# A change to a kernel

A Trainium2 kernel in Tile. Each change is traced through the code before it is run; then its result is given, and at the end why.

## The inputs

The reference program's inputs, by name, type and shape:

~~~text
x: float32 [4, 256, 256]
ctx_1024: float32 [4, 4096, 256]
L0_xattn_Wq1: float32 [256, 512]
L0_xattn_Wk1: float32 [256, 512]
L0_xattn_Wv1: float32 [256, 512]
L0_xattn_Wk2: float32 [256, 512]
L0_xattn_Wv2: float32 [256, 512]
L0_xattn_Wo: float32 [512, 256]
L0_xattn_bo: float32 [256]
L0_attn_ln_w: float32 [256]
L0_attn_ln_b: float32 [256]
L0_attn_r_w1: float32 [256, 128]
L0_attn_r_b1: float32 [128]
L0_attn_r_w2: float32 [128, 1]
L0_attn_r_b2: float32 [1]
L0_attn_Wq: float32 [256, 256]
L0_attn_bq: float32 [256]
L0_attn_Wk: float32 [256, 256]
L0_attn_bk: float32 [256]
L0_attn_Wv: float32 [256, 256]
L0_attn_bv: float32 [256]
L0_attn_Wo: float32 [256, 256]
L0_attn_bo: float32 [256]
L0_attn_in_w: float32 [256, 1024]
L0_attn_conv_w: float32 [512, 4]
L0_attn_conv_b: float32 [512]
L0_attn_xproj_w: float32 [512, 48]
L0_attn_dt_w: float32 [16, 512]
L0_attn_dt_b: float32 [512]
L0_attn_A_log: float32 [512, 16]
L0_attn_Dp: float32 [512]
L0_attn_out_w: float32 [512, 256]
L0_ffn_router_w: float32 [8, 256]
L0_ffn_w_gate: float32 [8, 512, 256]
L0_ffn_w_up: float32 [8, 512, 256]
L0_ffn_w_down: float32 [8, 256, 512]
~~~

## The kernel

This version passes the check below. Parts that the changes do not touch are left out, as marked.

~~~python
from contextlib import ExitStack
import concourse.bass as bass
import concourse.tile as tile
from concourse import mybir
from concourse.masks import make_identity
from concourse._compat import with_exitstack
F32 = mybir.dt.float32
AF = mybir.ActivationFunctionType
ALU = mybir.AluOpType
AX = mybir.AxisListType
PSUM = bass.MemoryType.PSUM
P = 128
B, T, D = 4, 256, 256
S = 4096
NT = B * T // P
KD = D // P
H, HD = 8, 64
INNER = H * HD
NKEY = S + T
AH, AHD = 16, 16
KTOP = T // 4
NBOT = T - KTOP
DIN, DS, DC, DTR = 512, 16, 4, 16
NDT = DIN // P
NSS = B * NBOT
E, HID = 8, 512
# ... lines 27 to 29 left out
def bc(ap, axis, n):
    ap = ap.unsqueeze(axis)
    shape = list(ap.shape)
    shape[axis] = n
    return ap.to_broadcast(shape)
@with_exitstack
def perceiver_layer(ctx: ExitStack, tc: tile.TileContext, a: dict, out: bass.AP):
    nc = tc.nc
    const = ctx.enter_context(tc.tile_pool(name="const", bufs=1))
    resid = ctx.enter_context(tc.tile_pool(name="resid", bufs=1))
    small = ctx.enter_context(tc.tile_pool(name="small", bufs=2))
# ... lines 41 to 47 stand in the diff
    ones = const.tile([P, P], F32, name="ones")
    nc.gpsimd.memset(ones, 1.0)
# ... lines 50 to 53 left out
    def row_bc(name):
        t = const.tile([P, D], F32, name=f"{name}_bc")
# ... lines 56 to 117 left out
            st = small.tile([P, 6], F32, name="st")
# ... lines 119 to 137 left out
    def scaled(dst, src, rs, nm):
        for t in range(src.shape[1]):
            nc.scalar.activation(
                dst[:, t, :], src[:, t, :], AF.Identity, bias=nm[:, t : t + 1],
                scale=rs[:, t : t + 1],
# ... lines 143 to 147 left out
    def bank(name):
        return ps_m.tile([P, 512], F32, tag="m", name=name)
    def router(b, st):
# ... lines 151 to 155 left out
        one = small.tile([P, 2], F32, name="one")
# ... lines 157 to 162 left out
        ps = bank("psxn")
# ... lines 164 to 183 left out
        ps = bank("psh")
# ... lines 185 to 190 left out
        ps = bank("pssc")
# ... lines 192 to 216 left out
        ps = bank("psn")
# ... lines 218 to 223 left out
        nc.vector.scalar_tensor_tensor(
            out=pos, in0=ps[:, 0:2], scalar=float(NBOT), in1=low, op0=ALU.add, op1=ALU.subtract
        )
        nc.vector.tensor_tensor(pos, pos, top, ALU.mult)
        nc.vector.tensor_tensor(pos, pos, low, ALU.add)
        perm = bg.tile([P, 2, T], F32, tag="r0", name="perm")
        nc.vector.tensor_tensor(
            perm, bc(cs["posid"], 1, 2), bc(pos, 2, T), ALU.is_equal
        )
        yield 3.0, 0
        ua = st["ua"] = bg.tile([P, KD, T], F32, tag="ua", name="ua")
        ps = bank("psg")
        for c in range(KD):
            for h in range(2):
                nc.tensor.matmul(
                    ps[:, c * T : (c + 1) * T], xn2[:, h, c * P : (c + 1) * P], perm[:, h, :],
                    start=(h == 0), stop=(h == 1),
                )
        for c in range(KD):
            nc.scalar.activation(
                ua[:, c, :], ps[:, c * T : (c + 1) * T], AF.Identity,
                bias=cs["ln_b"][:, c : c + 1], scale=cs["ln_w"][:, c : c + 1],
            )
        permT = st["permT"] = bg.tile([P, 2, T], F32, tag="permT", name="permT")
        ps = bank("pspt")
        for q in range(2):
            for h in range(2):
                nc.tensor.transpose(
                    ps[:, q * T + h * P : q * T + (h + 1) * P],
                    perm[:, h, q * P : (q + 1) * P], ident,
# ... lines 254 to 263 stand in the diff
            yield 2.0, 0
        ua, dsort = st["ua"], st["dsort"]
        yield 3.0, 0
        qk = bg.tile([P, 2, KD, KTOP], F32, tag="r4", name="qk")
        ps = bank("psqk")
        for i, wt in enumerate((awq, awk)):
            for m in range(KD):
                for c in range(KD):
                    nc.tensor.matmul(
                        ps[:, (i * KD + m) * KTOP : (i * KD + m + 1) * KTOP],
                        wt[:, c, m * P : (m + 1) * P], ua[:, c, NBOT:],
                        start=(c == 0), stop=(c == KD - 1),
                    )
        for i, (bias, s) in enumerate(((cs["bqs"], AHD ** -0.5), (cs["bk"], 1.0))):
            for m in range(KD):
                nc.scalar.activation(
                    qk[:, i, m, :], ps[:, (i * KD + m) * KTOP : (i * KD + m + 1) * KTOP],
                    AF.Identity, bias=bias[:, m : m + 1], scale=s,
# ... lines 282 to 285 left out
        for m in range(KD):
            t = bg.tile([P, 8, KTOP], F32, tag=f"r{2 + m}", name=f"kbd{m}")
            nc.gpsimd.tensor_tensor(
                t, bc(qk[:, 1, m, :], 1, 8), bc(cs["hmask"], 2, KTOP), ALU.mult
# ... lines 290 to 293 left out
        ps = bank("psva")
# ... lines 295 to 308 left out
        ps = bank("psas")
# ... lines 310 to 324 left out
        ps = bank("psat")
# ... lines 326 to 332 left out
        ps = bank("psao")
        for m in range(KD):
            r = slice(m * KTOP, (m + 1) * KTOP)
# ... lines 336 to 341 left out
        nc.vector.tensor_tensor(
            oa, ps[:, : HH * AHD].rearrange("p (h d) -> p h d", d=AHD), bc(sm, 2, AHD), ALU.mult
# ... lines 344 to 346 left out
        ps = bank("psoT")
        nc.tensor.transpose(ps[:, :P], oa.rearrange("p h d -> p (h d)"), ident)
# ... lines 349 to 354 left out
        ps = bank("psad")
        for c in range(KD):
            nc.tensor.matmul(
                ps[P - KTOP :, :D], oaT[:, c, :], awo[:, c, :],
                start=(c == 0), stop=(c == KD - 1),
            )
        nc.vector.tensor_tensor(
            dsort[P - KTOP :, 1, :], ps[P - KTOP :, :D], cs["abo"][P - KTOP :, :], ALU.add
        )
# ... lines 364 to 370 stand in the diff
        zs = st["zs"] = bg.tile([P, NDT, NBOT], F32, tag="zs", name="zs")
        delta = st["delta"] = bg.tile([P, NDT, NBOT], F32, tag="delta", name="delta")
        def in_w(m):
            t = bg.tile(
                [P, 2, KD, P], F32, tag="ws" if m < 3 else "y", name="in_w",
# ... lines 376 to 382 stand in the diff
                    ],
                )
            return t
        def conv(m, xi):
            w, y = cs["conv_w"], xc[:, m, :]
            nc.gpsimd.tensor_scalar(
                out=y, in0=xi[:, 0:NBOT], scalar1=w[:, m, 0:1],
                scalar2=cs["conv_b"][:, m : m + 1], op0=ALU.mult, op1=ALU.add,
            )
            for j in range(1, DC):
                t = bg.tile([P, NBOT], F32, tag="r5", name="tap")
                nc.gpsimd.tensor_scalar(
                    out=t, in0=xi[:, j : j + NBOT], scalar1=w[:, m, j : j + 1], scalar2=None,
                    op0=ALU.mult,
                )
                nc.gpsimd.tensor_tensor(y, y, t, ALU.add)
# ... lines 399 to 404 left out
        for m in range(NDT):
            if m:
                yield 3.0, 0
            if m == 1:
                st["dt_w"] = stream(a["dt_w"], [DTR, DIN], "dt_w")
            ps = bank("psin")
# ... lines 411 to 426 left out
        ps = bank("pspr")
# ... lines 428 to 455 left out
        nc.scalar.activation(ev, ev, AF.Exp, scale=-1.0)
# ... lines 457 to 465 left out
    def ssm_scan(b, st):
        SG = 2
        xc, delta, y = st["xc"], st["delta"], st["y"]
        das, dbs, bbs, cbs = {}, {}, {}, {}
        def load(k, o):
            if k < K:
                t = bg.tile(
                    [P, SG, NBOT], F32, tag=("bb", "cb")[o], name=("bb", "cb")[o], bufs=2
                )
                nc.sync.dma_start(
                    out=t, in_=st["bcd"][o, SG * k : SG * (k + 1), :].partition_broadcast(P)
                )
                (bbs, cbs)[o][k] = t
        def make(i):
# ... lines 480 to 483 left out
            for j in range(2):
# ... lines 485 to 488 left out
                for s in range(SG):
                    nc.scalar.activation(
                        da[:, s, :], delta[:, m, :], AF.Exp,
                        scale=cs["amat"][:, m, SG * k + s : SG * k + s + 1],
                    )
                db = dbs[k, m] = bg.tile([P, SG, NBOT], F32, tag=tags[1][j], name="db")
                nc.gpsimd.tensor_tensor(db, bbs[k], bc(xc[:, m, :], 1, SG), ALU.mult)
        def scan(k, m):
            da, db = das[k, m], dbs[k, m]
# ... lines 498 to 502 left out
        def output(k, m):
            db = dbs[k, m]
# ... lines 505 to 507 left out
        K = DS // SG
# ... lines 509 to 515 left out
        for i in range(2 * K):
# ... lines 517 to 522 left out
            if h:
                load(k + 1, 1)
                load(k + 2, 0)
            make(i + 2)
    def ssm_scan_late(b, st):
        SG = 4
        K = DS // SG
        pool = late["pool"]
        xc, delta, y = st["xc"], st["delta"], st["y"]
        das, spread = {}, {}
        def load(k):
            if k < K:
                for o, name in enumerate(("bbl", "cbl")):
                    t = spread[k, o] = pool.tile([P, SG, NBOT], F32, tag=name, name=name, bufs=2)
                    nc.scalar.dma_start(
                        out=t,
                        in_=st["bcd"][o, SG * k : SG * (k + 1), :].partition_broadcast(P),
                    )
        def decay(i):
            k, m = divmod(i, NDT)
            if k < K:
                das[i] = pool.tile([P, SG, NBOT], F32, tag="dal", name="da", bufs=2)
                for s in range(SG):
                    nc.scalar.activation(
                        das[i][:, s, :], delta[:, m, :], AF.Exp,
                        scale=cs["amat"][:, m, SG * k + s : SG * k + s + 1],
# ... lines 549 to 560 stand in the diff
                    out=db[:, s, :], data0=das[i][:, s, :], data1=db[:, s, :],
# ... lines 562 to 583 stand in the diff
        for q, n in ((0, P), (1, NBOT - P)):
            for m in range(NDT):
                nc.tensor.matmul(
                    ps[:n, q * D : (q + 1) * D], zs[:, m, q * P : q * P + n],
                    ow[m // 2][:, m % 2, :], start=(m == 0), stop=(m == NDT - 1),
                )
            nc.scalar.copy(dsort[:n, q, :], ps[:n, q * D : (q + 1) * D])
        yield 2.5, 0.7
        ps = bank("psback")
        for h in range(2):
            for q in range(2):
                nc.tensor.matmul(
                    ps[:, h * D : (h + 1) * D], permT[:, q, h * P : (h + 1) * P],
# ... lines 597 to 599 left out
        nc.vector.tensor_tensor(xb, xb, ps, ALU.add)
    done = set()
    late = {}
    def routed(b):
        st = {}
# ... lines 605 to 607 left out
        start(attention(b, st))
        front = ssm_front(b, st)
# ... lines 610 to 615 stand in the diff
        done.add(b)
    now = [0.0]
    active = []
    def start(g):
        active.append([g, now[0], 0.0])
    def start_first(g):
        active.insert(0, [g, now[0], 0.0])
    def slot(budget):
        for item in list(active):
            if item[1] <= now[0] and item[2] <= budget:
                budget -= item[2]
                step(item)
    def step(item):
# ... lines 629 to 631 left out
        else:
            item[1:] = now[0] + r[0], r[1]
    QK = NKEY // 4
# ... lines 635 to 642 stand in the diff
    with ExitStack() as s1:
        ctp = s1.enter_context(tc.tile_pool(name="xctx", bufs=4))
        wk = s1.enter_context(tc.tile_pool(name="xwk", bufs=2))
        ps_s = s1.enter_context(tc.tile_pool(name="ps_s", bufs=1, space=PSUM))
        def load_weights(G, names, tag, bufs):
            hp = G % NHP
            t = wk.tile([P, len(names), KD, P], F32, tag=tag, name=tag, bufs=bufs)
            for i, name in enumerate(names):
                nc.sync.dma_start(
                    out=t[:, i],
                    in_=a[name].rearrange("(c p) m -> p c m", p=P)[:, :, hp * P : (hp + 1) * P],
                )
            return t
        def load_qk(G):
            return load_weights(G, ("wk2", "wk1", "wq1"), "wqk", 2)
        def load_v(G):
            return load_weights(G, ("wv2", "wv1"), "wv", 1)
        def load_ctx(b, g):
            t = ctp.tile([P, KD, CK], F32, tag="ctx", name="ctx")
            nc.sync.dma_start(
                out=t,
                in_=a["ctxT"][b].rearrange("(c p) k -> p c k", p=P)[:, :, g * CK : (g + 1) * CK],
            )
            return t
        wqk, wv = {0: load_qk(0)}, {}
        for b in range(B):
            nc.scalar.dma_start(
                out=x_sb[:, 2 * b : 2 * b + 2, :],
                in_=a["x"][b].rearrange("(h p) d -> p h d", p=P),
            )
        bo_bc = row_bc("xbo")
# ... lines 674 to 683 stand in the diff
            xb = x_sb[:, 2 * b : 2 * b + 2, :]
            mv = moments(xb)
# ... lines 686 to 688 left out
            nc.gpsimd.tensor_tensor(xb, xb, bc(bo_bc, 1, 2), ALU.add)
            yield
        def turn_x(b):
            x1Ts[b] = wk.tile([P, KD, T], F32, tag="x1T", name="x1T", bufs=1)
            ps = bank("psx1")
            for c in range(KD):
                for h in range(2):
                    nc.tensor.transpose(
                        ps[:, c * T + h * P : c * T + (h + 1) * P],
# ... lines 698 to 706 stand in the diff
                kts[G][:, :, k0 : k0 + n].rearrange("p q (k i) -> p q k i", i=32),
                ps.rearrange("p (k q i) -> p q k i", q=4, i=32),
            )
        def k_chunk(G, g):
            b = G // NHP
            if G not in kts:
                kts[G] = wk.tile([P, 4, QK], F32, tag="kt", name="kt")
            ct = load_ctx(b, g)
            ps = ps_m.tile([P, 512], F32, tag="m", name="psk")
            for c in range(KD):
                nc.tensor.matmul(
                    ps, wqk[G][:, 0, c, :], ct[:, c, :],
# ... lines 719 to 721 left out
        def k_self(G):
            x1T = x1Ts[G // NHP]
            if G not in kts:
                kts[G] = wk.tile([P, 4, QK], F32, tag="kt", name="kt")
            ps = ps_m.tile([P, 512], F32, tag="m", name="psks")
            for i, w in ((0, 1), (1, 2)):
                for c in range(KD):
                    nc.tensor.matmul(
                        ps[:, i * T : (i + 1) * T], wqk[G][:, w, c, :], x1T[:, c, :],
                        start=(c == 0), stop=(c == KD - 1),
                    )
            keys_out(G, SQ, ps[:, :T])
            qTs[G] = wk.tile([P, T], F32, tag="qT", name="qT")
            nc.scalar.activation(qTs[G], ps[:, T:], AF.Copy, scale=HD ** -0.5)
        def v_chunk(G, g):
            b = G // NHP
            n = 4 if g < NCH else 2
            v = wk.tile([P, n, P], F32, tag=f"v{n}", name="v", bufs=NCH if g < NCH else 1)
            ps = ps_m.tile([P, 512], F32, tag="m", name="psv")
            if g < NCH:
                ct = load_ctx(b, g)
            for i in range(n):
                for c in range(KD):
# ... lines 745 to 748 left out
                    nc.tensor.matmul(
                        ps[:, i * P : (i + 1) * P], lhsT, wv[G][:, w, c, :],
# ... lines 751 to 753 left out
                v.rearrange("p k d -> p (k d)"), ps[:, : n * P]
            )
# ... lines 756 to 770 stand in the diff
                wk.tile([P, QK], F32, tag=f"sp{j}", name=f"sp{j}") for j in range(2)
# ... lines 772 to 796 stand in the diff
            if n % 32 == 0:
                lss[b] = fin.tile([P, NHP, 8, 2], F32, tag="ls", name="ls", bufs=2)
            for j in range(2):
                nc.scalar.activation(
                    sps[n][j], sps[n][j], AF.Exp, bias=nbs[n][:, j : j + 1],
                    accum_out=lss[b][:, hp, s, j : j + 1],
                )
        def turn(n, j):
            m, i = divmod(n, 4)
            if i == 0:
                pts[m, j] = wk.tile([P, 4, QK], F32, tag=f"pt{j}", name=f"pt{j}", bufs=1)
            nc.vector.transpose(pts[m, j][:, i, :], sps[n][j])
        def values(m, j0, j1):
            if j0 == 0:
                pos[m] = ps_m.tile([P, P], F32, tag="m", name="po")
            for k in range(j0, j1):
                for j in range(2):
                    nc.tensor.matmul(
                        pos[m][j * HD : (j + 1) * HD, :],
                        vts[m // 2, k // 4][:, k % 4, j * HD : (j + 1) * HD],
                        pts[m, j][:, :, k * 32 : (k + 1) * 32],
                        start=(k == 0), stop=(k == NJ - 1),
                    )
            if j1 == NJ:
                G, half = divmod(m, 2)
                b, hp = divmod(G, NHP)
                if half == 0:
                    aos[b, hp] = fin.tile([P, T], F32, tag="ao", name="ao", bufs=NHP + 1)
                nc.scalar.copy(aos[b, hp][:, half * P : (half + 1) * P], pos[m])
                if m % 8 == 7:
                    start_first(finish_batch(b))
        def finish_batch(b):
            yield 1.0, 0.5
            ps = bank("psl")
            nc.tensor.matmul(
                ps[:32, :64], dm, lss[b].rearrange("p h s j -> p (h s j)"),
                start=True, stop=True,
            )
            rl = fin.tile([32, NHP, 8, 2], F32, tag="rl", name="rl")
            nc.vector.reciprocal(rl.rearrange("p h s j -> p (h s j)"), ps[:32, :64])
            def spread(hp):
                dg = fin.tile([32, 2, 8, 32], F32, tag="x1", name="dg")
                nc.vector.tensor_tensor(
                    dg, bc(rl[:, hp].rearrange("p s j -> p j s"), 3, 32),
                    bc(bc(dm[:32, :], 1, 8), 1, 2), ALU.mult,
# ... lines 842 to 844 left out
            for hp in range(NHP):
                yield 1.5, 0.5
                ps = bank("psr")
                for j in range(2):
                    nc.tensor.matmul(
                        ps[j * HD : (j + 1) * HD, :T], ones[:32, :HD],
# ... lines 851 to 865 left out
            nc.vector.tensor_tensor(xb, xb, ps, ALU.add)
            start(routed(b))
        with tc.manual_schedule():
# ... lines 869 to 877 left out
            wv[0] = load_v(0)
            N = 8 * NG
            for n in range(N + 2):
                G, s = divmod(n, 8)
                new, old = n < N, 1 <= n <= N
                pieces, took = [], 1.75
                if s == 5 and G + 1 < NG:
                    wv[G + 1] = load_v(G + 1)
                if s % 4 == 1:
                    m, took = n // 4 - 1, 1.95
                    if m >= 0:
                        pieces = [
                            lambda i=i: values(m, i, min(i + 9, NJ)) for i in range(0, NJ, 9)
# ... lines 891 to 893 left out
                        lambda g=g: v_chunk(G, g) for g in range(3 * s - 6, 3 * s - 3)
                    ]
                elif G + 1 < NG:
                    if s == 0:
                        wqk[G + 1] = load_qk(G + 1)
                    pieces = {
                        0: [lambda g=g: k_chunk(G + 1, g) for g in range(3)],
                        6: [lambda g=g: k_chunk(G + 1, g) for g in range(3, 6)],
                        7: [lambda: k_self(G + 1)]
                        + [lambda g=g: k_chunk(G + 1, g) for g in range(6, 8)],
                    }[s]
                def piece(i):
                    if i < len(pieces):
                        pieces[i]()
                        now[0] += took
                if new:
                    scores(n)
                    now[0] += 2.1
                if old:
                    exps(n - 1)
# ... lines 914 to 944 stand in the diff
                        turn(n - 1, 0)
                        turn(n - 1, 1)
# ... lines 947 to 954 left out
    with ExitStack() as s4, tc.manual_schedule():
# ... lines 956 to 964 stand in the diff
        late["pool"] = s4.enter_context(tc.tile_pool(name="late", bufs=1))
        def load_expert(e):
            ts = []
            for name, n, m in (("gateT", KD, HID), ("upT", KD, HID), ("downT", NHC, D)):
                t = fw.tile([P, n, m], F32, tag=name, name=name)
                view = a[name].rearrange("e (c p) m -> p e c m", p=P)
                if isinstance(e, int):
                    nc.sync.dma_start(out=t, in_=view[:, e])
                else:
                    nc.sync.dma_start(
                        out=bc(t, 1, 1), in_=view[:, bass.ds(e, 1)]
                    )
                ts.append(t)
            return ts
# ... lines 979 to 985 left out
        def ranks(lg, n, name):
            rk = fp.tile([P, n, E], F32, name=f"rk{name}")
            gt = fp.tile([P, n, E, E], F32, name=f"gt{name}")
            eq = fp.tile([P, n, E, E], F32, name=f"eq{name}")
            other, own = bc(lg, 2, E), bc(lg, 3, E)
            nc.vector.tensor_tensor(gt, other, own, ALU.is_gt)
            nc.vector.tensor_tensor(eq, other, own, ALU.is_equal)
            nc.vector.tensor_tensor(eq, eq, bc(before, 1, n), ALU.mult)
            nc.vector.tensor_tensor(gt, gt, eq, ALU.add)
            nc.vector.tensor_reduce(out=rk, in_=gt, axis=AX.X, op=ALU.add)
            return rk
        def weights_of(lg, rk, n, name):
            comb = fp.tile([P, n, E], F32, name=f"comb{name}")
            two = fp.tile([P, n, E], F32, name=f"two{name}")
# ... lines 1000 to 1003 left out
            nc.vector.tensor_reduce(out=mx, in_=lg, axis=AX.X, op=ALU.max)
            nc.vector.tensor_tensor(comb, lg, bc(mx, 2, E), ALU.subtract)
            nc.scalar.activation(comb, comb, AF.Exp)
            nc.vector.tensor_tensor(comb, comb, two, ALU.mult)
            sm = fp.tile([P, n], F32, name=f"fsm{name}")
            nc.vector.tensor_reduce(out=sm, in_=comb, axis=AX.X, op=ALU.add)
            nc.vector.reciprocal(sm, sm)
            nc.vector.tensor_scalar_mul(sm, sm, 0.5)
            nc.vector.tensor_tensor(comb, comb, bc(sm, 2, E), ALU.mult)
            return comb, two
# ... lines 1014 to 1020 stand in the diff
                            ps[:, (2 * c + j) * P : (2 * c + j + 1) * P],
                            x4[:, t + j, c * P : (c + 1) * P], ident,
                        )
                nc.scalar.copy(
                    x4T[:, :, t * P : (t + 2) * P], ps.rearrange("p (c i) -> p c i", c=KD)
                )
# ... lines 1027 to 1033 stand in the diff
                        ps[:, t * E : (t + 1) * E], x4T[:, c, t * P : (t + 1) * P],
                        routerT[:, c, :], start=(c == 0), stop=(c == KD - 1),
                    )
            nc.vector.tensor_copy(lg.rearrange("p t e -> p (t e)"), ps[:, : n * E])
            return lg
        def gated(pg, pu, out, n):
            sg = fk.tile([P, 512], F32, name="sg")
            nc.scalar.activation(sg[:, :n], pg[:, :n], AF.Tanh, scale=0.5)
            nc.vector.scalar_tensor_tensor(
                out=sg[:, :n], in0=sg[:, :n], scalar=1.0, in1=pg[:, :n],
# ... lines 1044 to 1049 stand in the diff
            layernorm(x4[:, :4, :], x_sb[:, :4, :])
            yield 1.0
# ... lines 1052 to 1054 left out
            x4d = dram.tile([n * P, D], F32, name="x4d", bufs=1)
# ... lines 1056 to 1063 left out
            yield 2.0
            prev = fp.tile([P, n + 1, E], F32, name="prev")
# ... lines 1066 to 1072 stand in the diff
            )
            nc.tensor.matmul(
# ... lines 1075 to 1078 left out
            full = fp.tile([P, E, n], F32, name="full")
            nblk = fp.tile([P, E], F32, name="nblk")
            nc.vector.tensor_tensor(full, bc(num, 2, n), bc(i128, 1, E), ALU.is_gt)
            nc.vector.tensor_reduce(out=nblk, in_=full, axis=AX.X, op=ALU.add)
            bb = fp.tile([P, E, E], F32, name="bbe")
            sb = fp.tile([P, E], F32, name="sbe")
            nc.vector.tensor_tensor(bb, before, bc(nblk, 1, E), ALU.mult)
            nc.vector.tensor_reduce(out=sb, in_=bb, axis=AX.X, op=ALU.add)
            end = fp.tile([P, E], F32, name="ende")
            nc.vector.tensor_tensor(end, sb, nblk, ALU.add)
            past = fp.tile([1, NB, E], F32, name="past")
            nc.vector.tensor_tensor(
                past, bc(end[:1], 1, NB), bc(iblk[:1], 2, E), ALU.is_le
            )
            eb = fp.tile([1, NB], F32, name="eb")
            nc.vector.tensor_reduce(out=eb, in_=past, axis=AX.X, op=ALU.add)
            ebi = fp.tile([1, NB], I32, name="ebi")
            nc.vector.tensor_scalar(
                out=ebi, in0=eb, scalar1=float(E - 1), scalar2=None, op0=ALU.min
            )
            weights = {}
            def load(j):
                if j < NB:
                    e = nc.values_load(
                        ebi[0:1, j : j + 1], engines=[mybir.EngineType.SP],
                        min_val=0, max_val=E - 1,
                    )
                    weights[j] = load_expert(e)
# ... lines 1107 to 1109 left out
            slot = fp.tile([P, n, E], F32, name="slot")
# ... lines 1111 to 1114 left out
            mine = fp.tile([P, 2, n, E], F32, name="mine")
            sl = fp.tile([P, 2, n], F32, name="sl")
            wt = fp.tile([P, 2, n], F32, name="wt")
            for dst, src in ((sl, slot), (wt, comb)):
                for k in range(2):
                    nc.vector.scalar_tensor_tensor(
                        out=mine[:, k], in0=rk, scalar=float(k), in1=src,
                        op0=ALU.is_equal, op1=ALU.mult,
                    )
                nc.vector.tensor_reduce(out=dst, in_=mine, axis=AX.X, op=ALU.add)
# ... lines 1125 to 1127 left out
            over = fp.tile([P, 2 * n, NB - 1], F32, name="over")
            nc.vector.tensor_tensor(
                over, bc(slf, 2, NB - 1), bc(e128[:, 1:], 1, 2 * n), ALU.is_ge
            )
            blk = fp.tile([P, 2 * n], F32, name="blk")
            nc.vector.tensor_reduce(out=blk, in_=over, axis=AX.X, op=ALU.add)
            place = fp.tile([P, 2 * n], F32, name="place")
            nc.vector.scalar_tensor_tensor(
                out=place, in0=blk, scalar=-float(P), in1=slf, op0=ALU.mult, op1=ALU.add
            )
            inb = fp.tile([P, 2, n, NB], F32, name="inb")
            nc.vector.tensor_tensor(
                inb.rearrange("p k t j -> p (k t) j"), bc(blk, 2, NB), bc(iblk, 1, 2 * n),
                ALU.is_equal,
            )
            nc.vector.tensor_tensor(inb, inb, bc(bc(tokids, 1, 2), 3, NB), ALU.mult)
            at = fp.tile([P, 2 * n, P], F32, name="at")
            nc.vector.tensor_tensor(
# ... lines 1146 to 1152 stand in the diff
                    start=(i == 0), stop=(i == 2 * n - 1),
                )
            tok = fp.tile([P, NB], I32, name="tok")
            nc.vector.tensor_copy(tok, ps[:, :NB])
            yield 2.0
            ys = dram.tile([NB * P, D], F32, name="ysd", bufs=1)
            xgs, xTs, hs = {}, {}, {}
            def gather(j):
                if j < NB:
                    xgs[j] = fp.tile([P, D], F32, tag="xg", name="xg", bufs=4)
                    nc.gpsimd.indirect_dma_start(
                        out=xgs[j], out_offset=None, in_=x4d,
                        in_offset=bass.IndirectOffsetOnAxis(ap=tok[:, j : j + 1], axis=0),
                    )
# ... lines 1167 to 1180 stand in the diff
                            ps[:, m * P : (m + 1) * P],
# ... lines 1182 to 1218 stand in the diff
            gs = {}
            for i in range(2 * n + 2):
                if i < 2 * n:
                    t, k = divmod(i, 2)
                    g = gs[i] = fp.tile([P, D], F32, tag="yg", name="yg", bufs=4)
                    nc.gpsimd.indirect_dma_start(
                        out=g, out_offset=None, in_=ys,
                        in_offset=bass.IndirectOffsetOnAxis(
                            ap=sli[:, k * n + t : k * n + t + 1], axis=0
                        ),
                    )
                if i >= 2:
                    t, k = divmod(i - 2, 2)
                    nc.vector.scalar_tensor_tensor(
                        out=x_sb[:, t, :], in0=gs[i - 2], scalar=wt[:, k, t : t + 1],
                        in1=x_sb[:, t, :], op0=ALU.mult, op1=ALU.add,
# ... lines 1235 to 1238 left out
        routerT = fp.tile([P, KD, E], F32, name="routerT_sb")
        nc.sync.dma_start(out=routerT, in_=a["routerT"].rearrange("(c p) m -> p c m", p=P))
        before = fp.tile([P, E, E], F32, name="before")
        nc.gpsimd.memset(before, 1.0)
        nc.gpsimd.affine_select(
            out=before, in_=before, compare_op=ALU.is_gt, fill=0.0, base=0,
            pattern=[[1, E], [-1, E]], channel_multiplier=0,
        )
        iblk = iota("iblk", [NB], [[1, NB]])
        i128 = iota("i128", [NG6], [[P, NG6]])
        e128 = iota("e128", [NB], [[P, NB]])
        tokids = fp.tile([P, NG6], F32, name="tokids")
        nc.gpsimd.iota(
            tokids, pattern=[[P, NG6]], base=0, channel_multiplier=1,
# ... lines 1253 to 1266 stand in the diff
                for n0 in range(0, nt * P, 512):
# ... lines 1268 to 1274 stand in the diff
                                    pp[:, :n], wt[:, c, m * P : (m + 1) * P],
                                    x4T[:, c, n0 : n0 + n], start=(c == 0), stop=(c == KD - 1),
                                )
                        sg = fk.tile([P, 512], F32, name="sg")
                        gated(pg, pu, hT[:, m, n0 : n0 + n], n)
                        yield n * 0.0067
# ... lines 1281 to 1287 stand in the diff
                            start=(m == 0), stop=(m == NHC - 1),
                        )
                    nc.vector.scalar_tensor_tensor(
                        out=x_sb[:, t0 + t, :], in0=pd[:, :D], scalar=comb[:, t, e : e + 1],
                        in1=x_sb[:, t0 + t, :], op0=ALU.mult, op1=ALU.add,
                    )
                    if e == E - 1:
                        nc.sync.dma_start(out=outr[:, t0 + t, :], in_=x_sb[:, t0 + t, :])
                    yield 1.72
        for took in ordered():
            now[0] += took
            slot(5.0)
        while B - 1 not in done:
            now[0] += 1.0
            slot(5.0)
        for took in experts(NT - 2, 2):
            now[0] += took
            slot(5.0)
        while active:
            now[0] += 1.0
            slot(5.0)
def _layout(i):
    x, f = "L0_xattn_", "L0_attn_"
    r = {
        "x": i["x"],
        "ctxT": i["ctx_1024"].transpose(0, 2, 1),
        "wq1": i[x + "Wq1"], "wk1": i[x + "Wk1"], "wv1": i[x + "Wv1"],
        "wk2": i[x + "Wk2"], "wv2": i[x + "Wv2"], "xwo": i[x + "Wo"], "xbo": i[x + "bo"],
# ... lines 1316 to 1343 left out
~~~

## The check

Each version is built for the chip and then run in the instruction-level simulator with its race detector on. The run must end, and the outputs must be finite and agree with the reference within bounds. A version can fail by a data race, a semaphore race, a deadlock, NaN or inf, wrong values, a read of memory that it has not written, or a refusal by the build. The simulator fills memory that was never written with NaN and refuses most reads of bytes that still belong to an earlier tile. Tile gives a tile its slot at its first write; tiles of one tag take their slots in the order in which the code first writes them, while other ready work may be reordered; a deadlock over slots is found when the kernel is built.

## Change 1, to the kernel above

~~~diff
--- before.py
+++ after.py
@@ -41,7 +41,7 @@
     bg = ctx.enter_context(tc.tile_pool(name="bg", bufs=1))
     dram = ctx.enter_context(tc.tile_pool(name="dram", bufs=2, space=bass.MemoryType.DRAM))
     fin = ctx.enter_context(tc.tile_pool(name="fin", bufs=1))
-    ps_m = ctx.enter_context(tc.tile_pool(name="ps_m", bufs=2, space=PSUM))
+    ps_m = ctx.enter_context(tc.tile_pool(name="ps_m", bufs=3, space=PSUM))
     x_sb = resid.tile([P, NT, D], F32, name="x_sb")
     ident = const.tile([P, P], F32, name="ident")
     make_identity(nc, ident)
@@ -254,10 +254,12 @@
                 )
         nc.scalar.copy(permT.rearrange("p q t -> p (q t)"), ps)
         st["dsort"] = bg.tile([P, 2, D], F32, tag="dsort", name="dsort")
+    def queue():
+        return nc.scalar if late else nc.sync
     def attention(b, st):
         def weight(name):
             t = bg.tile([P, KD, D], F32, tag="wa", name=name, bufs=2)
-            nc.sync.dma_start(out=t, in_=a[name].rearrange("(c p) m -> p c m", p=P))
+            queue().dma_start(out=t, in_=a[name].rearrange("(c p) m -> p c m", p=P))
             return t
         awq, awk = weight("awq"), weight("awk")
         while "ua" not in st:
@@ -364,7 +366,7 @@
         st["attended"] = True
     def stream(view, shape, name):
         t = bg.tile(shape, F32, tag="ws", name=name, bufs=3)
-        nc.sync.dma_start(out=t, in_=view)
+        queue().dma_start(out=t, in_=view)
         return t
     def ssm_front(b, st):
         xc = st["xc"] = bg.tile([P, NDT, NBOT], F32, tag="xc", name="xc")
@@ -376,7 +378,7 @@
                 bufs=3 if m < 3 else 1,
             )
             for j in range(2):
-                nc.sync.dma_start(
+                queue().dma_start(
                     out=t[:, j],
                     in_=a["in_w"].rearrange("(c p) (j m i) -> p c j m i", p=P, j=2, i=P)[
                         :, :, j, m, :
@@ -549,12 +551,13 @@
                     )
         load(0)
         load(1)
+        yps = st["yps"] = late["psum"].tile([P, 2, 512], F32, name="yps")
         decay(0)
         yield 2.0, 0
         for i in range(K * NDT):
             k, m = divmod(i, NDT)
             decay(i + 1)
-            db = pool.tile([P, SG, NBOT], F32, tag="dbl", name="db", bufs=1)
+            db = pool.tile([P, SG, NBOT], F32, tag="dbl", name="db", bufs=2)
             nc.vector.tensor_tensor(db, spread[k, 0], bc(xc[:, m, :], 1, SG), ALU.mult)
             for s in range(SG):
                 nc.vector.tensor_tensor_scan(
@@ -562,22 +565,23 @@
                     initial=0.0, op0=ALU.mult, op1=ALU.add,
                 )
             nc.vector.tensor_tensor(db, db, spread[k, 1], ALU.mult)
-            nc.vector.tensor_tensor(db[:, :2], db[:, :2], db[:, 2:], ALU.add)
-            nc.vector.tensor_tensor(db[:, 0], db[:, 0], db[:, 1], ALU.add)
-            nc.vector.tensor_tensor(y[:, m, :], y[:, m, :], db[:, 0], ALU.add)
+            for s in range(SG):
+                nc.tensor.matmul(
+                    yps[:, m // 2, (m % 2) * NBOT : (m % 2 + 1) * NBOT], ident, db[:, s, :],
+                    start=(k == 0 and s == 0), stop=(k == K - 1 and s == SG - 1),
+                )
             if m == NDT - 1:
                 load(k + 2)
-            yield 4.6, 4.5
+            yield 3.9, 3.8
     def ssm_back(b, st):
         zs, y, dsort, permT = st["zs"], st["y"], st["dsort"], st["permT"]
-        ow = [
-            stream(
-                a["out_w"].rearrange("(c p) m -> p c m", p=P)[:, 2 * i : 2 * i + 2, :],
-                [P, 2, D], "out_w",
-            )
-            for i in range(2)
-        ]
-        yield 5.0, 1.0
+        ow = st["ow"]
+        if "yps" in st:
+            for i in range(2):
+                v = y[:, 2 * i : 2 * i + 2, :].rearrange("p m t -> p (m t)")
+                nc.vector.tensor_tensor(v, v, st["yps"][:, i, : 2 * NBOT], ALU.add)
+        else:
+            yield 5.0, 1.0
         nc.vector.tensor_tensor(zs, zs, y, ALU.mult)
         yield 2.5, 0
         ps = bank("pssd")
@@ -610,6 +614,13 @@
         next(front)
         yield from router(b, st)
         yield from front
+        st["ow"] = [
+            stream(
+                a["out_w"].rearrange("(c p) m -> p c m", p=P)[:, 2 * i : 2 * i + 2, :],
+                [P, 2, D], "out_w",
+            )
+            for i in range(2)
+        ]
         yield 3.0, 0
         yield from (ssm_scan_late if late else ssm_scan)(b, st)
         yield from ssm_back(b, st)
@@ -635,8 +646,8 @@
     SQ = S // 4
     CK = 512
     NCH = S // CK
-    OFF = 149
-    PIECES = ((0, 363), (363, 875), (875, QK))
+    SU = (149, 1323)
+    ORDER = ((1, 213, 725), (0, 875, QK), (0, 363, 875), (1, 0, 213), (0, 0, 363), (1, 725, QK))
     NHP = H // 2
     NG = B * NHP
     NJ = QK // 32
@@ -674,10 +685,19 @@
         wo = fin.tile([P, NHC, D], F32, name="xwo_sb")
         nc.scalar.dma_start(out=wo, in_=a["xwo"].rearrange("(c p) m -> p c m", p=P))
         load_consts()
-        dm = fin.tile([P, 32], F32, name="dm")
+        same = fin.tile([P, 4, 32], F32, name="same")
+        dm = same[:, 0, :]
         nc.vector.tensor_reduce(
             out=dm, in_=ident.rearrange("p (c i) -> p i c", c=4), axis=AX.X, op=ALU.add
         )
+        for q in range(1, 4):
+            nc.vector.tensor_copy(same[:, q, :], dm)
+        quarter = fin.tile([P, 4, 2], F32, name="quarter")
+        nc.vector.tensor_reduce(
+            out=quarter[:, :, 0], in_=ident.rearrange("p (c i) -> p c i", c=4), axis=AX.X,
+            op=ALU.add,
+        )
+        nc.vector.tensor_copy(quarter[:, :, 1], quarter[:, :, 0])
         x1Ts, x1s = {}, {}
         def norm(b):
             x1s[b] = fin.tile([P, 2, D], F32, tag="x1", name="x1")
@@ -698,9 +718,9 @@
                         x1s[b][:, h, c * P : (c + 1) * P], ident,
                     )
             nc.scalar.copy(x1Ts[b].rearrange("p c t -> p (c t)"), ps)
-        su = [ps_s.tile([P, 3 * 512], F32, name=f"su{j}") for j in range(2)]
+        su = ps_s.tile([P, 5 * 512], F32, name="su")
         kts, qTs, vts, sps, nbs, pts, pos, aos, lss = ({} for _ in range(9))
-        m2s, nms = {}, {}
+        mqs, nms = {}, {}
         def keys_out(G, k0, ps):
             n = ps.shape[1] // 4
             nc.scalar.copy(
@@ -756,15 +776,14 @@
             vts[G, g] = v
         def scores(n):
             G, s = divmod(n, 8)
-            for lo, hi in PIECES:
+            for j, lo, hi in ORDER:
+                r = slice(j * HD, (j + 1) * HD)
                 for q in range(4):
-                    for j in range(2):
-                        r = slice(j * HD, (j + 1) * HD)
-                        nc.tensor.matmul(
-                            su[j][q * 32 : (q + 1) * 32, OFF + lo : OFF + hi],
-                            qTs[G][r, s * 32 : (s + 1) * 32], kts[G][r, q, lo:hi],
-                            start=True, stop=True,
-                        )
+                    nc.tensor.matmul(
+                        su[q * 32 : (q + 1) * 32, SU[j] + lo : SU[j] + hi],
+                        qTs[G][r, s * 32 : (s + 1) * 32], kts[G][r, q, lo:hi],
+                        start=True, stop=True,
+                    )
         def copy_max(n):
             nms[n] = wk.tile([P, 2], F32, tag="nm", name="nm")
             sps[n] = [
@@ -772,25 +791,22 @@
             ]
             for j in range(2):
                 nc.vector.tensor_scalar(
-                    out=sps[n][j], in0=su[j][:, OFF : OFF + QK], scalar1=1.0, scalar2=None,
+                    out=sps[n][j], in0=su[:, SU[j] : SU[j] + QK], scalar1=1.0, scalar2=None,
                     op0=ALU.mult, op1=ALU.max, accum_out=nms[n][:, j : j + 1],
                 )
-        def stat_turn(n):
-            st = su[1][:2, OFF + QK : OFF + QK + P]
-            nc.tensor.transpose(st, nms[n], ident)
-            m2s[n] = wk.tile([2, 32], F32, tag="m2", name="m2")
+            mq = mqs[n] = wk.tile([P, 4, 2], F32, tag="mq", name="mq")
+            nc.vector.tensor_tensor(mq, bc(nms[n], 1, 4), quarter, ALU.mult)
+        def stat(n):
+            st = su[:, 0:8]
+            nc.tensor.matmul(
+                st, same.rearrange("p q i -> p (q i)"),
+                mqs[n].rearrange("p q j -> p (q j)"), start=True, stop=True,
+            )
+            nbs[n] = wk.tile([P, 2], F32, tag="nb", name="nb")
             nc.vector.tensor_reduce(
-                out=m2s[n], in_=st.rearrange("p (q i) -> p i q", q=4), axis=AX.X, op=ALU.max,
+                out=nbs[n], in_=st.rearrange("p (q j) -> p j q", q=4), axis=AX.X, op=ALU.max,
                 negate=True,
             )
-        def stat_back(n):
-            st = su[1][:, OFF + QK + P : OFF + QK + P + 2]
-            for q in range(4):
-                nc.tensor.matmul(
-                    st[q * 32 : (q + 1) * 32, :], m2s[n], ident[:2, :2], start=True, stop=True,
-                )
-            nbs[n] = wk.tile([P, 2], F32, tag="nb", name="nb")
-            nc.vector.tensor_copy(nbs[n], st)
         def exps(n):
             G, s = divmod(n, 8)
             b, hp = divmod(G, NHP)
@@ -914,31 +930,27 @@
                 if new:
                     copy_max(n)
                 piece(0)
-                slot(0.5)
                 if s % 4 != 1:
+                    slot(0.5)
                     piece(1)
                     if old:
                         turn(n - 1, 0)
                     if new:
-                        stat_turn(n)
+                        stat(n)
+                        now[0] += 0.3
                     if old:
                         turn(n - 1, 1)
                     slot(0.5)
                     piece(2)
-                    if new:
-                        stat_back(n)
-                        now[0] += 0.4
                     slot(2.9)
                 else:
-                    if new:
-                        stat_turn(n)
                     slot(1.5)
                     piece(1)
+                    if new:
+                        stat(n)
+                        now[0] += 0.3
                     slot(2.8)
                     piece(2)
-                    if new:
-                        stat_back(n)
-                        now[0] += 0.4
                     slot(1.5)
                     piece(3)
                     if old:
@@ -956,9 +968,8 @@
         fp = s4.enter_context(tc.tile_pool(name="ffn", bufs=1))
         fw = s4.enter_context(tc.tile_pool(name="ffw", bufs=3))
         fk = s4.enter_context(tc.tile_pool(name="ffk", bufs=3))
-        ps_g = s4.enter_context(tc.tile_pool(name="ps_g", bufs=2, space=PSUM))
-        ps_u = s4.enter_context(tc.tile_pool(name="ps_u", bufs=2, space=PSUM))
-        ps_d = s4.enter_context(tc.tile_pool(name="ps_d", bufs=2, space=PSUM))
+        ps_g = s4.enter_context(tc.tile_pool(name="ps_g", bufs=3, space=PSUM))
+        late["psum"] = s4.enter_context(tc.tile_pool(name="ps_y", bufs=1, space=PSUM))
         outr = out.rearrange("b (h p) d -> p (b h) d", p=P)
         NG6 = 2 * (B - 1)
         NB = (2 * NG6 * P - E) // P + E
@@ -1014,7 +1025,7 @@
         def turned(x4, n, name):
             x4T = fp.tile([P, KD, n * P], F32, name=f"x4T{name}")
             for t in range(0, n, 2):
-                ps = ps_d.tile([P, 512], F32, tag="d", name="psx4")
+                ps = bank("psx4")
                 for c in range(KD):
                     for j in range(2):
                         nc.tensor.transpose(
@@ -1027,7 +1038,7 @@
             return x4T
         def logits(x4T, n, name):
             lg = fp.tile([P, n, E], F32, name=f"lg{name}")
-            ps = ps_d.tile([P, 512], F32, tag="d", name="pslg")
+            ps = bank("pslg")
             for t in range(n):
                 for c in range(KD):
                     nc.tensor.matmul(
@@ -1044,6 +1055,7 @@
                 op0=ALU.add, op1=ALU.mult,
             )
             nc.vector.tensor_tensor(out, sg[:, :n], pu[:, :n], ALU.mult)
+        first = {}
         def ordered():
             n = NG6
             x4 = fp.tile([P, n, D], F32, name="x4o")
@@ -1066,7 +1078,7 @@
             nc.vector.memset(prev[:, 0, :], 0.0)
             for t in range(n):
                 nc.vector.tensor_tensor(prev[:, t + 1, :], prev[:, t, :], two[:, t, :], ALU.add)
-            ps = ps_d.tile([P, 512], F32, tag="d", name="pscnt")
+            ps = bank("pscnt")
             cnt, num = ps[:, : n * E], ps[:, n * E : (n + 1) * E]
             nc.tensor.matmul(
                 cnt, cs["tri"], two.rearrange("p t e -> p (t e)"), start=True, stop=False
@@ -1146,7 +1158,7 @@
                 at, bc(cs["posid"][:, :P], 1, 2 * n), bc(place, 2, P), ALU.is_equal
             )
             yield 1.0
-            ps = ps_d.tile([P, 512], F32, tag="d", name="pstok")
+            ps = bank("pstok")
             for i in range(2 * n):
                 nc.tensor.matmul(
                     ps[:, :NB], at[:, i, :], inb[:, i // n, i % n, :],
@@ -1167,14 +1179,14 @@
             def turn_block(j):
                 if j < NB:
                     xTs[j] = fk.tile([P, KD, P], F32, name="xTb")
-                    ps = ps_d.tile([P, 512], F32, tag="d", name="psxb")
+                    ps = bank("psxb")
                     for c in range(KD):
                         nc.tensor.transpose(
                             ps[:, c * P : (c + 1) * P], xgs[j][:, c * P : (c + 1) * P], ident
                         )
                     nc.scalar.copy(xTs[j].rearrange("p c i -> p (c i)"), ps[:, : KD * P])
-            def half(j, pool, i, tag):
-                ps = pool.tile([P, 512], F32, tag=tag, name=f"p{tag}b")
+            def half(j, i):
+                ps = ps_g.tile([P, 512], F32, tag="g", name=f"p{i}b")
                 for m in range(NHC):
                     for c in range(KD):
                         nc.tensor.matmul(
@@ -1182,37 +1194,41 @@
                             weights[j][i][:, c, m * P : (m + 1) * P], xTs[j][:, c, :],
                             start=(c == 0), stop=(c == KD - 1),
                         )
+                    if m % 2:
+                        yield 0.9
                 return ps
             def down(j):
                 if j < 0:
                     return
-                ps = ps_d.tile([P, 512], F32, tag="d", name="pdb")
+                ps = bank("pdb")
                 for m in range(NHC):
                     nc.tensor.matmul(
                         ps[:, :D], hs[j][:, m, :], weights[j][2][:, m, :],
                         start=(m == 0), stop=(m == NHC - 1),
                     )
+                    if m == 1:
+                        yield 0.86
                 y = fk.tile([P, D], F32, name="yb")
                 nc.scalar.copy(y, ps[:, :D])
                 nc.sync.dma_start(out=ys[j * P : (j + 1) * P, :], in_=y)
+                yield 0.86
             for j in range(4):
                 gather(j)
             yield 3.0
             turn_block(0)
             for j in range(NB):
-                pg = half(j, ps_g, 0, "g")
-                yield 1.8
-                pu = half(j, ps_u, 1, "u")
+                pg = yield from half(j, 0)
+                pu = yield from half(j, 1)
                 turn_block(j + 1)
                 hs[j] = fk.tile([P, NHC, P], F32, name="hb")
                 gated(pg, pu, hs[j].rearrange("p m i -> p (m i)"), 512)
                 gather(j + 4)
-                yield 2.3
-                down(j - 1)
-                load(j + 2) if j else None
-                yield 1.72
-            down(NB - 1)
-            yield 1.72
+                yield 0.5
+                yield from down(j - 1)
+                if j:
+                    load(j + 2)
+            yield from down(NB - 1)
+            first.update({e: load_expert(e) for e in range(2)})
             start(collect(n, ys, sli, wt))
         def collect(n, ys, sli, wt):
             yield 3.0, 0
@@ -1253,14 +1269,14 @@
             allow_small_or_imprecise_dtypes=True,
         )
         def experts(t0, nt):
-            weights = {0: load_expert(0)}
+            weights = dict(first)
             x4 = fp.tile([P, nt, D], F32, name=f"x4{t0}")
             layernorm(x4, x_sb[:, t0 : t0 + nt, :])
             x4T = turned(x4, nt, t0)
             lg = logits(x4T, nt, t0)
             comb = None
             for e in range(E):
-                if e + 1 < E:
+                if 0 < e < E - 1:
                     weights[e + 1] = load_expert(e + 1)
                 wg_, wu_, wd_ = weights[e]
                 hT = fp.tile([P, NHC, nt * P], F32, tag=f"hT{t0}", name="hTe", bufs=2)
@@ -1268,7 +1284,7 @@
                     n = min(512, nt * P - n0)
                     for m in range(NHC):
                         pg = ps_g.tile([P, 512], F32, tag="g", name="pg")
-                        pu = ps_u.tile([P, 512], F32, tag="u", name="pu")
+                        pu = ps_g.tile([P, 512], F32, tag="g", name="pu")
                         for pp, wt in ((pg, wg_), (pu, wu_)):
                             for c in range(KD):
                                 nc.tensor.matmul(
@@ -1281,7 +1297,7 @@
                 if comb is None:
                     comb, _ = weights_of(lg, ranks(lg, nt, t0), nt, t0)
                 for t in range(nt):
-                    pd = ps_d.tile([P, 512], F32, tag="d", name="pde")
+                    pd = bank("pde")
                     for m in range(NHC):
                         nc.tensor.matmul(
                             pd[:, :D], hT[:, m, t * P : (t + 1) * P], wd_[:, m, :],
~~~

### Trace

1. Hunks in order.
- `ps_m` bufs 2→3 (PSUM tag "m").
- `queue()`: weight, `stream` and `in_w` loads move to `nc.scalar` once `late` is filled.
- `ssm_scan_late`: new PSUM tile `yps` [P,2,512]; `dbl` bufs 2; three VectorE adds replaced by identity matmuls accumulating into `yps`.
- `ssm_back`: reads `st["ow"]`; adds `yps` into `y`.
- `routed`: the two `out_w` streams (tag "ws") are now issued before the scan.
- `SU`, `ORDER` replace `OFF`, `PIECES`; `su` becomes one 5-bank tile; `scores` loop reordered; `copy_max` gains `mq`.
- `same` and `quarter` constants; `stat` replaces `stat_turn` and `stat_back`.
- FFN: `ps_g` bufs 3; `ps_u`, `ps_d` dropped; `ps_y` added; tag "d" tiles become `bank`; `half` and `down` become generators; `first` preloads experts 0 and 1.

2. PSUM budget. Stage s1: `ps_m` 3 + `su` 5×512 fp32 = 5 banks, total 8. Stage s4: `ps_m` 3 + `ps_g` 3 + `yps` 2 = 8 banks. Both fit exactly.

3. `yps` layout. NBOT = 256 − 64 = 192, NDT = 4, SG = 4, K = 16/4 = 4, so 16 trips. The output is `yps[:, m // 2, (m % 2) * NBOT : (m % 2 + 1) * NBOT]`, all 128 partitions:
- m=0: bank 0, columns 0..192; m=1: bank 0, columns 192..384;
- m=2: bank 1, columns 0..192; m=3: bank 1, columns 192..384.
Each output lies inside one bank; fp32 `ident` and fp32 `db[:, s, :]` are both in SBUF, so the operands are legal.

4. Do two accumulation groups share a bank while both are open? `k, m = divmod(i, NDT)` makes k the outer index, and `start=(k == 0 and s == 0)` is true once per m. The Trainium skill, "PSUM — Partial Sum Buffer", states that a start matmul clears the written-bits of the whole 2 KiB bank on the quadrants it writes, and that a later matmul without start overwrites where the bit is clear. The run by hand for bank 0:
- i=0 (k=0, m=0): s=0 start, clears bank 0, writes columns 0..192; s=1..3 add. Columns hold states 0..3.
- i=1 (k=0, m=1): s=0 start, clears the bits of all of bank 0 on all four quadrants, columns 0..192 included; sets 192..384.
- i=4 (k=1, m=0): s=0 has start False and finds clear bits, so it overwrites; s=1..3 add. States 0..3 of m=0 are gone.
- i=5 (k=1, m=1): bits set since i=1, adds correctly.
- Bank 1 repeats this: i=3 clears the bits of m=2, i=6 overwrites.
- Last trips i=12..15: m=0 and m=2 end with states 4..15 only; m=1 and m=3 hold all 16.
The region is inside `tc.manual_schedule()`, matmuls complete in program order on TensorE, and i=4 must follow i=0 in the same columns; the data chain through `dbl` (2 slots) puts i=1 between them. The code as printed gives finite, wrong sums for channels 0..127 and 256..383. The simulator follows the written-bits, so it reproduces the loss.

5. Is the late path reached? `yield from (ssm_scan_late if late else ssm_scan)(b, st)` is chosen after router and front. Batch 3 starts from `finish_batch(3)`, launched at m=31, the very end of the attention loop; s4 contains `while B - 1 not in done`, so batch 3 is expected to be still active there. Lines 947 to 954 are left out. `late["pool"]` is set at the top of s4, and `late["psum"]` before it, so `yps` has its pool. The lost term reaches the output through `y += yps`, `zs * y`, `out_w`, `dsort`, `permT` and `x_sb`. It is 4 of 16 states in half the channels, for 192 tokens of one batch. The bounds are not printed.

6. Read of `yps`. `st["yps"][:, i, : 2 * NBOT]` covers columns 0..384, all written by matmuls. One PSUM input only. No unwritten read here.

7. `su` columns. QK = 4352/4 = 1088. j=0 spans 149..1237, j=1 spans 1323..2411, below 2560. Pieces:
- (0,0,363): 149..512, bank 0; (0,363,875): 512..1024, bank 1; (0,875,1088): 1024..1237, bank 2.
- (1,0,213): 1323..1536, bank 2; (1,213,725): 1536..2048, bank 3; (1,725,1088): 2048..2411, bank 4.
No piece crosses a bank, and both heads are fully covered. All have start and stop True, so cleared bits lose nothing.

8. Do two row tiles write one bank? j=0 uses operand partitions 0..63, j=1 uses 64..127, and bank 2 now takes both. The same skill page says different row tiles may not write one bank × quadrant at the same time. In `ORDER` the banks run 3, 2 (j=0), 1, 2 (j=1), 0, 4. Between (0,875) and (1,0) stand four 512-column matmuls of row tile 0 into bank 1; the q=0 one uses the same row and column tile as the earlier bank-2 write. Matmuls start and end in order, which gives separation in time, but no semaphore lies between them. A conflict report is possible, in the first `scores` call; whether the detector credits the intervening matmuls is not decided by the printed lines.

9. `stat`. `su[:, 0:8]` is in bank 0, below column 149. `same[p, q, i]` = 1 when p mod 32 = i. `mq[p, q, j]` = `nms[p, j]` when p//32 = q. Output row p', column (q, j) = `nms[32q + p' mod 32, j]`; max over q, negated, equals the old bias. This is a full-array matmul into bank 0; it waits on `mq`, which follows the VectorE reads of `su`, which follow the scores. Its start clears only finished groups. `quarter` and `same` are fully written before the loop; `dm` as `same[:, 0, :]` keeps shape [128,32]. `stat(n)` is issued in trip n in both branches, ahead of `exps(n)` in trip n+1.

10. Tag "ws", 3 slots. `ow` now holds two slots through the scan. In `ssm_front`, `dt_w` and the earlier `in_w` tiles are read before the generator ends, so the slots free. Another batch's front could need slots while these are held; that overlap rests on left-out yields. In the late phase the loads sit on the ScalarE queue behind the front's own activations, so the releases precede them.

11. FFN slots. Tag "g": pg, pu per block, 3 slots; the fourth tile takes the first pg's slot after `gated`, already issued. `pdb` now stays open across one yield at m == 1: a background step may take other "m" tiles, with two slots spare, and each tile is its own bank, so its group is unharmed. `first` loads experts 0 and 1 after `down(NB - 1)`; `experts` loads e+1 for e = 1..6, giving 2..7. All eight are present. With `fw` bufs 3, expert 3 takes expert 0's slot after its reads.

12. Weighing. The cleared written-bits in `yps` (step 4) are certain on every schedule once the late scan runs, and give finite wrong values. The bank-2 row-tile sharing (step 8) would be met earlier but is only possible, with `ORDER` spacing the writes. The slot questions show no cycle in printed lines. The forecast is wrong values.

Verdict before the run: it gives wrong values (chance of passing: 10 in 100).

### Result

The version failed with a data race.

~~~text
PsumBankConflict: PSUM bank conflict (core 0): PE WRITE(su_166) and the earlier PE WRITE(su_166) both use PSUM bank 5, partitions 0-31, and nothing orders them: the earlier instruction is PE instruction #29 and engine PE is only synchronized with PE instructions through #24. PSUM collision: two Tensor Engine matmuls from different row tiles (stationary operands at SBUF partitions 0 and 64, tiling mode 64x32) write the same PSUM bank quadrant (partitions 0-31 and 0-31) without ordering. The PE array runs different row tiles of one tiling mode concurrently; on trn2 this is NRT error 1004 (PSUM_COLLISION) at 4 or more fp32 columns per matmul and silently wrong sums at 1-2 columns.
Prior Instruction I-260 :  PE Matmult out=[dt.float32@su_166_set+1024:[[2560, 32], [1, 213]]] in=[dt.float32@kt_169_set+875:[[4352, 64], [1, 213]], dt.float32@qT_247_set:[[256, 64], [1, 32]]] start_tensor_calc=True stop_tensor_calc=True tile_size=(64, 32) tile_position=(0, 0) 
Current Instruction I-268 :  PE Matmult out=[dt.float32@su_166_set+1323:[[2560, 32], [1, 213]]] in=[dt.float32@kt_169_set+278528:[[4352, 64], [1, 213]], dt.float32@qT_247_set+16384:[[256, 64], [1, 32]]] start_tensor_calc=True stop_tensor_calc=True tile_size=(64, 32) tile_position=(64, 0) 
~~~

## Trying a fix

Step 8 names it: I-260 is `(0, 875, QK)` for q=0, I-268 `(1, 0, 213)`, with row tiles 0 and 64 sharing one bank of `su`. A VectorE read between them must order them. Step 4's cleared bits in `yps` are mended too.

~~~diff
--- before.py
+++ after.py
@@ -569,5 +569,6 @@
                 nc.tensor.matmul(
                     yps[:, m // 2, (m % 2) * NBOT : (m % 2 + 1) * NBOT], ident, db[:, s, :],
-                    start=(k == 0 and s == 0), stop=(k == K - 1 and s == SG - 1),
+                    start=(k == 0 and s == 0 and m % 2 == 0),
+                    stop=(k == K - 1 and s == SG - 1),
                 )
             if m == NDT - 1:
@@ -648,5 +649,5 @@
     NCH = S // CK
     SU = (149, 1323)
-    ORDER = ((1, 213, 725), (0, 875, QK), (0, 363, 875), (1, 0, 213), (0, 0, 363), (1, 725, QK))
+    ORDER = ((1, 213, 725), (0, 875, QK), (0, 363, 875), (0, 0, 363), (1, 725, QK), (1, 0, 213))
     NHP = H // 2
     NG = B * NHP
@@ -778,4 +779,6 @@
             G, s = divmod(n, 8)
             for j, lo, hi in ORDER:
+                if (j, lo) == (1, 0):
+                    copy_max(n, 0)
                 r = slice(j * HD, (j + 1) * HD)
                 for q in range(4):
@@ -785,16 +788,17 @@
                         start=True, stop=True,
                     )
-        def copy_max(n):
-            nms[n] = wk.tile([P, 2], F32, tag="nm", name="nm")
-            sps[n] = [
+        def copy_max(n, j):
+            if j == 0:
+                nms[n] = wk.tile([P, 2], F32, tag="nm", name="nm")
+                sps[n] = [
                 wk.tile([P, QK], F32, tag=f"sp{j}", name=f"sp{j}") for j in range(2)
             ]
-            for j in range(2):
-                nc.vector.tensor_scalar(
-                    out=sps[n][j], in0=su[:, SU[j] : SU[j] + QK], scalar1=1.0, scalar2=None,
-                    op0=ALU.mult, op1=ALU.max, accum_out=nms[n][:, j : j + 1],
-                )
-            mq = mqs[n] = wk.tile([P, 4, 2], F32, tag="mq", name="mq")
-            nc.vector.tensor_tensor(mq, bc(nms[n], 1, 4), quarter, ALU.mult)
+            nc.vector.tensor_scalar(
+                out=sps[n][j], in0=su[:, SU[j] : SU[j] + QK], scalar1=1.0, scalar2=None,
+                op0=ALU.mult, op1=ALU.max, accum_out=nms[n][:, j : j + 1],
+            )
+            if j == 1:
+                mq = mqs[n] = wk.tile([P, 4, 2], F32, tag="mq", name="mq")
+                nc.vector.tensor_tensor(mq, bc(nms[n], 1, 4), quarter, ALU.mult)
         def stat(n):
             st = su[:, 0:8]
@@ -929,5 +933,5 @@
                     exps(n - 1)
                 if new:
-                    copy_max(n)
+                    copy_max(n, 1)
                 piece(0)
                 if s % 4 != 1:
~~~

Head 0's copy waits for its `su` writes, and the last piece of head 1 waits for that copy because both touch bank 2. Head 1's copy orders the next trip likewise. In `yps` one start per bank leaves the odd m's bits clear, so its first write overwrites. PSUM stays at 8 banks and no tile is added. The risks are a wait that is not drawn between disjoint columns of one bank, and slot trouble in left-out lines. Chance of passing: 77 in 100.

The patched version stopped with an error in the simulator.

~~~text
RuntimeError: I-14113: start=False matmul into yps_13356 outside an open accumulation group in that PSUM bank (none started, already stopped, or the data belongs to another group): missing start=True?
~~~

### A second try, on top of the first

The row-tile conflict in `su` is gone and the run goes further; the first patch's repair of `yps` fell short. I-14113 is a matmul into `yps` with start False and no open group of its own. One place fits, though the message does not name it: m=1 or m=3 at k=3, s=0, after the even m has stopped in that bank. Restoring start for every m would bring back step 4's loss, because four sums share two banks across k. A repair has to open, close and read each group before another starts in its bank. The four states of one trip can form that group, with bank `i % 2` and an add into `y[:, m, :]` after it; `ssm_back` then must not add `yps` again.

~~~diff
--- before.py
+++ after.py
@@ -568,8 +568,8 @@
             for s in range(SG):
                 nc.tensor.matmul(
-                    yps[:, m // 2, (m % 2) * NBOT : (m % 2 + 1) * NBOT], ident, db[:, s, :],
-                    start=(k == 0 and s == 0 and m % 2 == 0),
-                    stop=(k == K - 1 and s == SG - 1),
-                )
+                    yps[:, i % 2, :NBOT], ident, db[:, s, :],
+                    start=(s == 0), stop=(s == SG - 1),
+                )
+            nc.vector.tensor_tensor(y[:, m, :], y[:, m, :], yps[:, i % 2, :NBOT], ALU.add)
             if m == NDT - 1:
                 load(k + 2)
@@ -578,9 +578,5 @@
         zs, y, dsort, permT = st["zs"], st["y"], st["dsort"], st["permT"]
         ow = st["ow"]
-        if "yps" in st:
-            for i in range(2):
-                v = y[:, 2 * i : 2 * i + 2, :].rearrange("p m t -> p (m t)")
-                nc.vector.tensor_tensor(v, v, st["yps"][:, i, : 2 * NBOT], ALU.add)
-        else:
+        if "yps" not in st:
             yield 5.0, 1.0
         nc.vector.tensor_tensor(zs, zs, y, ALU.mult)
~~~

Each trip now starts a group at s=0, stops it at s=3 and reads it before that bank is started again two trips later, so no start can clear a sum still needed. Every state enters `y` once: 16 trips of 4 cover four m of 16 states. TensorE still sums the states, and one VectorE add per trip returns. PSUM stays at 8 banks. The remaining risk is a fault later in the expert stage or in left-out lines. Chance of passing: 86 in 100.

The patched version passed the check.

The run confirms that both faults are gone in the simulator; the patched version was not run on a chip. The patch cures them, and the first patch's run had already got past the `su` conflict with the head-0 wait in place. It gives up overlap: the `(1, 0, 213)` piece waits for all of head 0's copy, and one VectorE add per trip returns. "Step 4's cleared bits in `yps` are mended too" was false for the simulator, which refused the first patch's flags. By the written-bit rule those flags are sound on a chip: only the first matmul in each bank clears the bits, and the sums use disjoint columns. "A repair has to open, close and read each group before another starts in its bank" is therefore stricter than the chip's rule.

## Why change 1 failed

The rule is in the Trainium skill, "PSUM — Partial Sum Buffer", and the message agrees: different row tiles may not write one bank quadrant at once, and software must synchronize them. Before the change, the separate tiles `su[0]` and `su[1]` kept the heads in different banks.

By the message, a real overlap of matmuls this wide ends in error 1004 on the chip; whether seven intervening matmuls prevent the overlap is not shown by any run.

The runs showed a second refusal, in `yps`, under the first patch's flags. In the simulator a matmul with start False, as these are written, needs an accumulation group that is open in its bank. On the chip a start clears the bits of the whole bank on its quadrants, so sums that share a bank on the same quadrants cannot each open with one while another is unfinished. The failing version's own flags, with a start for every m, were not run as far as the late scan, so the loss in step 4 rests on that rule.

The trace in hindsight. Step 8 found the shared bank and the missing semaphore, then softened it: "Matmuls start and end in order, which gives separation in time". The order is true; the separation was assumed. The Trainium skill, "TensorE: Matmul & The Clock Gate", says in-order matmuls on different tiles still overlap, so order alone does not keep the two writes apart in time.

Step 12 then called the conflict "only possible, with `ORDER` spacing the writes" and ranked it under the `yps` fault. The printed `scores` loop has no wait between the pieces, so the pair is unordered on every schedule, in the first call, long before the late scan.

Step 8's count of four holds between the two pieces; for the reported q=0 pair, seven matmuls intervene (three of 213 columns, four of 512). The columns and banks in steps 2, 3 and 7 recount correctly. Step 4's account of the bits holds by the written-bit rule, though no run reached its loss. Its sentence "The simulator follows the written-bits, so it reproduces the loss" was not sound: the second message shows that the simulator also refuses a matmul with start False outside an open accumulation group in its bank, so the late scan might have been refused instead of ending in finite wrong values as step 12 forecast. The patched version orders the pair by a VectorE read and closes each `yps` group before its bank is started again.

To carry over. When PSUM tiles are merged so that matmuls from different row tiles (operands at partitions 0 and 64) land in one bank quadrant, look for a real wait between them or for a single row tile. Spacing them in issue order does not order them, and such a pair ranks ahead of any fault met later in the run. Where several sums share a bank, check also that each has had its last matmul before another start reaches that bank on the same quadrants. A start clears bits and not data, so a finished sum has to be read first only where its own columns are written again.
